# A change to a kernel

A Trainium2 kernel in Tile. Each change is traced through the code before it is run; then its result is given, and at the end why.

## The inputs

From the reference program:

~~~python
kernel_name = 'mk_adaln_d1_jaxref_r8_81eb31'
~~~

The reference program's inputs, by name, type and shape:

~~~text
L0_attn_x: float32 [32, 256, 128]
L0_attn_Wq: float32 [128, 128]
L0_attn_Wk: float32 [128, 128]
L0_attn_Wv: float32 [128, 256]
L0_attn_Wg: float32 [128, 256]
L0_attn_gk_w1: float32 [128, 16]
L0_attn_gk_w2: float32 [16, 128]
L0_attn_gk_b2: float32 [128]
L0_attn_g_norm_w: float32 [64]
L0_attn_Wo: float32 [256, 128]
L0_ffn_norm1_w: float32 [128]
L0_ffn_norm2_w: float32 [128]
L0_ffn_Wq: float32 [128, 128]
L0_ffn_Wdkv: float32 [64, 128]
L0_ffn_Wuk: float32 [128, 64]
L0_ffn_Wuv: float32 [128, 64]
L0_ffn_Wo: float32 [128, 128]
L0_ffn_ln_g: float32 [64]
L0_ffn_ln_b: float32 [64]
L0_ffn_gate_w: float32 [4, 128]
L0_ffn_gate_b: float32 [4]
L0_ffn_W1: float32 [4, 512, 128]
L0_ffn_b1: float32 [4, 512]
L0_ffn_W2: float32 [4, 128, 512]
L0_ffn_b2: float32 [4, 128]
L0_c: float32 [32, 128]
L0_wmod: float32 [128, 768]
~~~

## The kernel

This version passes the check below. Parts that the changes do not touch are left out, as marked.

~~~python
import sys
from contextlib import ExitStack, contextmanager
import concourse.bass as bass
import concourse.tile as tile
from concourse import mybir
from concourse._compat import with_exitstack
F32 = mybir.dt.float32
BF16 = mybir.dt.bfloat16
U32 = mybir.dt.uint32
AF = mybir.ActivationFunctionType
ALU = mybir.AluOpType
AX = mybir.AxisListType
PSUM = bass.MemoryType.PSUM
P = 128
L = 256
GH, GDK, GDV = 4, 32, 64
CH = 64
MID = 64
AH, AD = 16, 8
NE, FF = 4, 512
FC = FF // P
LAT = 64
NEG = -(2.0 ** 120)
T = 2 * L
NT = T // P
GROUPS = (3, 3, 3, 3, 2)
DENSE = 2
GT = max(GROUPS) * NT
NBLK = max(GROUPS) * NT + NE - 1
WROW = FF + FC * P + FC + P
ENGINES = ("PE", "DVE", "ACT", "POOL", "SP")
class Held:
    def __init__(self, kind, name, look, key):
        self.kind, self.name, self.look, self.key = kind, name, look, key
        self.reads, self.writes, self.left, self.real = [], [], 0, None
class View:
    def __init__(self, held, ap, steps=()):
        self.held, self.ap, self.steps = held, ap, steps
    def _then(self, f):
        return View(self.held, f(self.ap), self.steps + (f,))
    def __getitem__(self, k):
        return self._then(lambda a: a[k])
    def rearrange(self, *args, **kw):
        return self._then(lambda a: a.rearrange(*args, **kw))
    def unsqueeze(self, at):
        return self._then(lambda a: a.unsqueeze(at))
    def to_broadcast(self, shape):
        return self._then(lambda a: a.to_broadcast(shape))
    def bitcast(self, dt):
        return self._then(lambda a: a.bitcast(dt))
    @property
    def shape(self):
        return self.ap.shape
    def now(self):
        ap = self.held.real
        for f in self.steps:
            ap = f(ap)
        return ap
    def box(self):
        if self.held.whole:
            return None
        (row, n), *free = self.ap.ap
        size = 2 if self.ap.dtype == BF16 else 4
        p = self.ap.start_partition()
        lo = self.ap.offset - p * row
        return p, p + n, lo * size, (lo + sum(s * (k - 1) for s, k in free) + 1) * size
def meet(a, b):
    return a is None or b is None or (a[0] < b[1] and b[0] < a[1] and a[2] < b[3] and b[2] < a[3])
class Op:
    def __init__(self, key):
        self.key, self.ways, self.deps, self.helds, self.after = key, [], set(), [], []
        self.soon, self.apart, self.behind = False, 0, None
class Hand:
    def __init__(self, plan, engine, real):
        self.plan, self.engine, self.real = plan, engine, real
    def __getattr__(self, name):
        def call(*args, **kw):
            f = sys._getframe(1)
            self.plan.record(self.engine, getattr(self.real, name), name, args, kw, f.f_lineno)
        return call
class Plan:
    def __init__(self, nc, tc, kinds):
        self.nc, self.tc, self.kinds = nc, tc, kinds
        self.ops, self.key, self.step = [], 0.0, 0.0
        self.joined = self.choice = None
        self.soon, self.apart = False, 0
        self.also = [], []
        self.tensor = Hand(self, "PE", nc.tensor)
        self.vector = Hand(self, "DVE", nc.vector)
        self.scalar = Hand(self, "ACT", nc.scalar)
        self.gpsimd = Hand(self, "POOL", nc.gpsimd)
        self.sync = Hand(self, "SP", nc.sync)
    WAIT = {"PE": 300, "DVE": 300, "ACT": 300, "POOL": 0, "SP": 0}
    GAIN = 1.0
    TURN = 400
    def at(self, start, span, ops):
        self.key, self.step = start, span / ops
    def held(self, kind, name, look, whole=False):
        h = Held(kind, name, look, self.key)
        h.whole = whole
        return h
    def fixed(self, ap):
        h = Held(None, None, ap, self.key)
        h.whole, h.real = False, ap
        return View(h, ap)
    def token(self):
        h = Held(None, None, None, self.key)
        h.whole = True
        return View(h, None)
    @contextmanager
    def with_tokens(self, reads=(), writes=()):
        self.also = reads, writes
        yield
        self.also = [], []
    def tile(self, kind, shape, name, dt=F32):
        pool, full, slots, spare, whole, look = self.kinds[kind]
        view = View(self.held(kind, name, look, whole), look)
        if dt != F32:
            view = view.bitcast(dt)
        n = 1
        for k in shape[1:]:
            n *= k
        flat = view[0 : shape[0], 0:n]
        if len(shape) == 2:
            return flat
        names = "abcd"[: len(shape) - 1]
        return flat.rearrange(
            f"p ({' '.join(names)}) -> p {' '.join(names)}",
            **{c: k for c, k in zip(names[1:], shape[2:])},
        )
    def record(self, engine, call, name, args, kw, line, reads=None, writes=None, ns=None, land=0):
# ... lines 132 to 163 left out
    def port(self, engine, name, writes, reads):
        if engine == "POOL":
            return name not in ("memset", "iota", "dma_start")
        if engine != "DVE":
            return False
        def inside(v):
            return v.held.kind not in ("ps", "sc") and v.ap is not None
        tensors = [v for v in reads if inside(v) and v.ap.free_size() > 1]
        fast = name in ("tensor_scalar", "tensor_copy") and all(map(inside, (*writes, *reads)))
        return fast or (len(tensors) > 1 and name not in ("bn_stats", "bn_aggr"))
# ... lines 174 to 186 left out
            return 190 + n * {"affine_select": 0.9, "tensor_scalar": 5.2}.get(name, 2.1), 0
# ... lines 188 to 194 left out
        per = 1.94 if name == "tensor_tensor_scan" else 1.05
        return 150 + n * per + 60 * (pointers + (name == "stream_shuffle")), 0
    def new(self):
        op = Op(self.key)
        op.soon, op.apart = self.soon, self.apart
        self.key += self.step
        self.ops.append(op)
        return op
    @contextmanager
    def together(self, ns=None):
        op = self.joined = self.new()
        op.add = ns is None
        yield
        self.joined = None
        if ns is not None:
            op.ways[0][1] = ns
    @contextmanager
    def either(self):
        self.choice = self.new()
        yield
        self.choice = None
    def run(self, window):
# ... lines 217 to 231 left out
        for op in ops:
            for h in op.helds:
                if h.kind and h not in placed:
                    placed.add(h)
                    h.key, h.taken = op.key, False
                    queue[h.kind].append(h)
        for q in queue.values():
# ... lines 239 to 244 left out
        while len(order) < len(ops):
# ... lines 246 to 249 left out
            for op in ready:
# ... lines 251 to 257 left out
                for kind, hs in need.items():
                    fr = free[kind]
                    spare = self.kinds[kind][3]
                    if len(fr) < len(hs):
                        ok = False
                        break
                    if len(fr) - len(hs) < spare:
# ... lines 265 to 267 left out
                        if max(h.key for h in hs) > q[oldest[kind]].key + 1e-9 and len(hs) == 1:
                            ok = False
                            break
                    slot = max(slot, sorted(fr)[len(hs) - 1] + 60)
# ... lines 272 to 274 left out
                for way in op.ways:
# ... lines 276 to 279 left out
                    if op.apart:
                        t = max(t, last + op.apart)
                    for d in op.deps:
                        alike = d.engine == e and (e == "PE" or not d.land)
# ... lines 284 to 304 left out
            if op.apart:
                last = t
            op.way = way
            order.append(op)
            done.add(op)
            ready.remove(op)
            for h in op.helds:
# ... lines 312 to 325 left out
    def stuck(self, ready, free, queue):
        return "no instruction can go on: " + str([(op.key, op.ways[0][2][0][3]) for op in ready])
    def emit(self):
        def now(x):
            return x.now() if isinstance(x, View) else x
        for op in self.order:
            for call, args, kw, line in op.way[2]:
                for h in op.helds:
                    if h.kind and h.real is None:
                        pool, full, *_ = self.kinds[h.kind]
                        h.real = pool.tile(list(full), F32, tag=h.kind, name=h.name)
                with self.nc.source_location(__file__, line):
                    op.made = call(*(now(x) for x in args), **{k: now(x) for k, x in kw.items()})
            if op.behind is not None and op.behind not in op.deps:
                self.tc.add_manual_dep(
                    op.made.ins, op.behind.made.ins.name,
                    mybir.DependencyInfo(mybir.DependencyClass.Sync, mybir.DependencyReason.SCHED_ONLY),
                )
def bc(ap, at, n):
    out = ap.unsqueeze(at)
    shape = list(out.shape)
    shape[at] = n
    return out.to_broadcast(shape)
@with_exitstack
def adaln_block(ctx: ExitStack, tc: tile.TileContext, d, out):
    nc = tc.nc
    x_d = d["x"]
    B = x_d.shape[0]
    NSTEP = B // 2
    const = ctx.enter_context(tc.tile_pool(name="const", bufs=1))
    dram = ctx.enter_context(tc.tile_pool(name="dram", bufs=1, space=bass.MemoryType.DRAM))
    with tc.tile_pool(name="looks", bufs=1) as looks:
        look = looks.tile([P, 2048], F32, name="look")
    kinds = {}
    for kind, n, slots, spare in (
        ("wide", 2048, 8, 1), ("mid", 512, 34, 4), ("half", 256, 12, 3), ("small", 128, 12, 1),
        ("tiny", 64, 24, 2), ("w", WROW, 3, 0), ("sc", 2048, 1, 0), ("ps", 512, 4, 1),
    ):
        space = {"space": PSUM} if kind in ("sc", "ps") else {}
        pool = ctx.enter_context(tc.tile_pool(name="p_" + kind, bufs=slots, **space))
        kinds[kind] = (pool, [P, n], slots, spare, bool(space), look[:, 0:n])
    R = Plan(nc, tc, kinds)
    nc.scalar.preload_act_table_set("natural_log_exp_and_others")
    def keep(shape, name, dt=F32):
        return R.fixed(const.tile(list(shape), dt, name=name)[:])
    def load(name, shape, eng, key):
        R.at(key, 0.0, 1)
        t = keep(shape, "w_" + name)
        eng.dma_start(t, d[name])
        return t
    state = {}
    wmod = R.tile("wide", [P, 6 * P], "wmod")
    cT = load("cT", [P, B], R.sync, -9.0)
    R.at(-8.9, 0.02, 1)
    R.scalar.dma_start(wmod[:, 0 : 2 * P], d["wmod"][:, 0 : 2 * P])
    cs = keep([P, 1028], "w_consts")
    ident, bd, tri = cs[:, 0:128], cs[:, 128:384], cs[:, 384:512]
    cos, sin, jm = cs[:, 512:768], cs[:, 768:1024], cs[:, 1024:1028]
    for at, end, src, key, eng in (
        (0, 128, 0, -8.8, R.gpsimd), (128, 512, 512, -7.0, R.gpsimd), (512, 1028, 1408, -4.0, R.sync)
    ):
        R.at(key, 0.0, 1)
        eng.dma_start(cs[:, at:end], d["consts"][:, src : src + end - at])
    gk1T = load("gk1T", [16, P], R.sync, -8.0)
    gk2 = load("gk2", [16, P], R.scalar, -8.0)
    a_wkv = load("a_wkv", [P, P + L], R.scalar, -7.9)
    gkc = keep([P, 2], "gkc")
    R.at(-7.8, 0.001, 1)
    R.sync.dma_start(gkc[:, 0:1], d["gkb"].rearrange("o p -> p o"))
    R.vector.tensor_scalar(gkc[:, 1:2], gkc[:, 0:1], -1.0, None, ALU.mult)
    a_wg = load("a_wg", [P, L], R.gpsimd, -7.7)
    a_wq = load("a_wq", [P, P], R.scalar, -7.6)
    cols = load("cols", [P, 21], R.sync, -7.5)
    gnw, n1w, n2w = cols[:, 0:1], cols[:, 1:2], cols[:, 2:3]
    lncol = keep([P, 2], "lncol")
    R.at(-4.6, 0.01, 1)
    for k in range(2):
        R.gpsimd.dma_start(lncol[k * LAT : (k + 1) * LAT, :], d["cols"][0:LAT, 3:5])
    lng, lnb = lncol[:, 0:1], lncol[:, 1:2]
    R.at(-6.0, 0.01, 1)
    R.scalar.dma_start(wmod[:, 2 * P : 6 * P], d["wmod"][:, 2 * P : 6 * P])
    a_wo = load("a_wo", [P, 2, P], R.gpsimd, -5.0)
    f_wd = load("f_wd", [P, LAT], R.gpsimd, -4.5)
    f_wq = keep([P, P], "w_f_wq")
    R.at(-4.4, 0.01, 1)
    R.gpsimd.dma_start(f_wq, d["f_wq"][:, 0, :])
    f_wk, f_wv = keep([P, P], "w_f_wk"), keep([P, P], "w_f_wv")
    R.at(-4.3, 0.01, 1)
    for k in range(2):
        R.gpsimd.dma_start(f_wk[k * LAT : (k + 1) * LAT, :], d["f_wk"][:, k, :])
        R.gpsimd.dma_start(f_wv[k * LAT : (k + 1) * LAT, :], d["f_wv"])
    gw = load("gw", [P, NE], R.gpsimd, -3.0)
    R.at(-3.0, 0.0, 1)
    gbb = keep([P, NE], "gbb")
    R.gpsimd.dma_start(gbb, d["gb"].partition_broadcast(P))
    R.at(-2.5, 0.001, 1)
    f_wo = keep([P, 2, P], "f_wo")
    R.gpsimd.memset(f_wo, 0.0)
    for g in range(4):
        for i in range(2):
            r, hd = 32 * g + (AD + 1) * (1 - i), 4 * g + i
            for h in range(2):
                R.gpsimd.dma_start(
                    f_wo[r : r + AD, h, :], d["f_wo"][(hd + 2 * h) * AD : (hd + 2 * h + 1) * AD, :]
                )
    counted = []
    R.at(-5.0, 0.001, 1)
    for name, n, step, channel in (("blk", NBLK, 1, 0), ("jrow", GT, P, 0), ("pcol", 1, 1, NE)):
        t = keep([P, n], name)
        R.gpsimd.iota(
            t, [[step, n]], base=0, channel_multiplier=channel,
            allow_small_or_imprecise_dtypes=True,
        )
        counted.append(t)
    blk, jrow, pcol = counted
    def filled(shape, name, value, key, dt=F32):
        R.at(key, 0.0, 1)
        t = keep(shape, name, dt)
        R.gpsimd.memset(t, value)
        return t
    eps5 = filled([P, 1], "eps5", 1e-5, -9.0)
    eps6 = filled([P, 1], "eps6", 1e-6, -9.0)
    one = filled([P, 1], "one", 1.0, -9.0)
    cmask = keep([P, P], "cmask")
    R.at(-6.9, 0.001, 1)
    R.vector.tensor_scalar(cmask, tri, 0.0, None, ALU.is_ge)
    R.vector.tensor_sub(cmask, cmask, ident)
    R.vector.tensor_scalar(cmask, cmask, -1.0, 1.0, ALU.mult, ALU.add)
    headsum = keep([P, P], "headsum")
    R.at(-5.5, 0.001, 1)
    R.gpsimd.memset(headsum, 0.0)
    for k in range(2):
        part = slice(k * GDV, (k + 1) * GDV)
        R.gpsimd.memset(headsum[part, part], 1.0)
    pri = keep([P, NE], "pri")
    R.at(-3.0, 0.0, 1)
    for e in range(NE):
        R.gpsimd.memset(pri[:, e : e + 1], float(NE - e))
    before = filled([P, P], "before", 1.0, -3.0, BF16)
    R.gpsimd.affine_select(before, before, [[1, P]], ALU.is_gt, 0.0, base=0, channel_multiplier=-1)
    onesb = filled([P, P], "onesb", 1.0, -3.0, BF16)
    none = filled([P, NE], "none", 0.0, -3.0)
    zrow = filled([P, P], "zrow", 0.0, -2.5)
    R.at(-4.0, 0.001, 1)
    identb = keep([P, P], "identb", BF16)
    R.vector.tensor_copy(identb, ident)
    mask = keep([P, P], "mask", BF16)
    R.vector.tensor_copy(mask, tri)
    R.at(-3.5, 0.001, 1)
    selc = keep([P, 4], "selc")
    R.vector.tensor_reduce(
        selc, ident.rearrange("p (g x j) -> p j g x", g=4, j=4)[:, :, :, 0:2], AX.XY, ALU.add
    )
    sel = keep([P, 4, P], "sel", BF16)
    R.vector.tensor_copy(sel, bc(selc, 2, P))
    nmx = [filled([P, 2, 4, 32], f"nmx{b}", 0.0, -2.9, BF16) for b in range(2)]
    vms = []
    for k in range(2):
        vm = filled([P, NT, AH, 32], f"vm{k}", 0.0, -2.8 + k)
        pairs = vm.rearrange("p n (h i) c -> p (n h) (i c)", i=2)
        R.gpsimd.memset(pairs[:, :, 2 * AD + 1 : 2 * AD + 2], 1.0)
        R.gpsimd.memset(pairs[:, :, 32 + AD : 32 + AD + 1], 1.0)
        places = pairs[:, :, AD + 1 : AD + 47].rearrange("p n (i c) -> p n i c", c=23)
        vms.append((vm, places[:, :, :, 0:AD]))
    def ps(name):
        return R.tile("ps", [P, 512], name)
    def sc(name):
        return R.tile("sc", [P, 4, 512], name)
    def mm(n, cols):
        return n * (2 * max(116, 0.88 * cols) + 8)
    def mm4(n, cols):
        return n * 2 * max(140, 1.04 * cols)
    def mmb(n, cols):
        return n * (22 + 0.43 * cols)
    def rsqrt(v, n, eps, scale, name):
        r = R.tile("tiny", [P, n], name)
        R.scalar.activation(r, v, AF.Ln, bias=eps, scale=scale)
        R.scalar.activation(r, r, AF.Exp, scale=-0.5)
        return r
    def normalise(dst, src, name, times=1):
        s6 = R.tile("tiny", [P, NT, 6], f"s6{name}")
        mv = R.tile("tiny", [P, NT, 2], f"mv{name}")
# ... lines 508 to 512 left out
        nb = R.tile("tiny", [P, NT], f"nb{name}")
        R.vector.scalar_tensor_tensor(nb, mv[:, :, 0], -1.0, r, ALU.mult, ALU.mult)
        for i in range(NT):
            to, of = dst[:, i, :], src[:, i, :]
            if times > 1:
                to, of = to.rearrange("p (k f) -> p k f", k=times), bc(of, 1, times)
            mean, rs = mv[:, i, 0:1], r[:, i : i + 1]
            with R.either():
                R.vector.tensor_scalar(to, of, mean, rs, ALU.subtract, ALU.mult)
                R.scalar.activation(to, of, AF.Identity, bias=nb[:, i : i + 1], scale=rs)
    def rms_normalise(dst, src, name):
        sq = R.tile("small", [P, P], f"sq{name}")
        ss = R.tile("tiny", [P, NT], f"ss{name}")
        for i in range(NT):
            R.scalar.activation(sq, src[:, i, :], AF.Square, accum_out=ss[:, i : i + 1])
        r = rsqrt(ss, NT, eps6, 1.0 / P, f"rr{name}")
        for i in range(NT):
            with R.either():
                R.vector.tensor_scalar(dst[:, i, :], src[:, i, :], r[:, i : i + 1], None, ALU.mult)
                R.scalar.activation(dst[:, i, :], src[:, i, :], AF.Copy, scale=r[:, i : i + 1])
    def transposed(src, name, width=P):
        pt = ps(f"tp{name}")
        with R.together(20 + NT * 115):
            for i in range(NT):
                R.tensor.transpose(pt[0:width, i * P : (i + 1) * P], src[:, i, :], ident)
        return pt
    def add(out, a, b):
        with R.either():
            R.gpsimd.tensor_add(out, a, b)
            R.vector.tensor_add(out, a, b)
    def mul(out, a, b):
        with R.either():
            R.gpsimd.tensor_mul(out, a, b)
            R.vector.tensor_mul(out, a, b)
    def log_sigmoid(ls, z):
        R.scalar.activation(ls, z, AF.Abs)
        R.scalar.activation(ls, ls, AF.Exp, scale=-1.0)
        R.scalar.activation(ls, ls, AF.Ln, bias=one)
        R.vector.scalar_tensor_tensor(ls, z, 0.0, ls, ALU.min, ALU.subtract)
    saT, caT, w12 = keep([P, B], "saT"), keep([P, B], "caT"), keep([P, P], "w12")
    mod_d = dram.tile([B, 4 * P], F32, name="mod_d")
    R.at(-8.5, 0.001, 1)
    csl, scT = keep([P, B], "csl"), keep([P, B], "scT")
    log_sigmoid(csl, cT)
    R.scalar.activation(csl, csl, AF.Exp)
# ... lines 558 to 565 left out
    R.vector.tensor_copy(saT, modT_ps[:, 0:B])
    R.vector.tensor_scalar(caT, modT_ps[:, B : 2 * B], 1.0, None, ALU.add)
    R.at(-7.5, 0.001, 1)
    w12_ps = ps("w12")[:, 0:P]
    with R.together(mm(1, P)):
        R.tensor.matmul(w12_ps, lhsT=gk1T, rhs=gk2, start=True, stop=True)
    R.vector.tensor_copy(w12, w12_ps)
    R.at(-5.0, 0.001, 1)
    mod_ps = ps("mod")[0:B]
    with R.together(mm(1, 512)):
        R.tensor.matmul(mod_ps, lhsT=scT, rhs=wmod[:, 2 * P : 6 * P], start=True, stop=True)
    mrow = R.tile("mid", [B, 4, P], "mrow")
    for j in (0, 3):
        m = mod_ps[:, j * P : (j + 1) * P]
        mag = R.tile("small", [B, P], f"mag{j}")
        R.scalar.activation(mag, m, AF.Abs)
        sg = R.tile("small", [B, P], f"sg{j}")
        R.vector.tensor_scalar(sg, m, 0.0, 2.0, ALU.is_ge, ALU.mult)
        R.vector.tensor_scalar(sg, sg, -1.0, None, ALU.add)
        R.vector.scalar_tensor_tensor(mrow[:, j, :], mag, 0.25, sg, ALU.max, ALU.mult)
    R.vector.tensor_copy(mrow[:, 1, :], mod_ps[:, P : 2 * P])
    R.vector.tensor_scalar(mrow[:, 2, :], mod_ps[:, 2 * P : 3 * P], 1.0, None, ALU.add)
    mod_rows = R.token()
    with R.with_tokens(writes=(mod_rows,)):
        R.sync.dma_start(mod_d, mrow.rearrange("b k f -> b (k f)"))
    wtab = dram.tile([P * NE, WROW], F32, name="wtab")
    wrows = wtab.rearrange("(p e) f -> p e f", e=NE)
    table = [R.token() for _ in range(4)]
    for key, t, eng, to, src in (
        (0.5, table[0], R.sync, wrows[:, :, 0:FF], d["w1"]),
        (0.8, table[1], R.sync, wrows[:, :, FF : 2 * FF], d["w2"].rearrange("p e c f -> p e (c f)")),
        (0.2, table[2], R.gpsimd, wrows[:, :, 2 * FF : 2 * FF + FC],
         cols[:, 5:21].rearrange("p (e c) -> p e c", e=NE)),
# ... lines 599 to 601 left out
        with R.with_tokens(writes=(t,)):
            eng.dma_start(to, src)
    def fetch(s):
        xt = R.tile("mid", [P, NT, P], f"x{s}")
        R.sync.dma_start(
            xt.rearrange("p (b i) f -> p b i f", b=2),
            x_d[2 * s : 2 * s + 2].rearrange("b (i p) f -> p b i f", p=P),
        )
        state[s] = {"x": xt}
    def fetch_mod(s, name, k, n):
        mod = R.tile("half" if n == 1 else "mid", [P, 2, n, P], f"mod_{name}{s}")
        with R.with_tokens(reads=(mod_rows,)):
            R.sync.dma_start(
                mod.rearrange("p b k f -> p b (k f)"),
                mod_d[2 * s : 2 * s + 2, k * P : (k + n) * P].partition_broadcast(P),
            )
        return mod
    def gla(s):
        xt = state[s]["x"]
        ga = fetch_mod(s, "a", 0, 1)
        xh = R.tile("mid", [P, NT, P], f"xh{s}")
        normalise(xh, xt, f"a{s}")
        pt = transposed(xh, f"a{s}")
        hT = R.tile("mid", [P, T], f"hT{s}")
        for b in range(2):
            g = 2 * s + b
            with R.either():
                R.vector.tensor_scalar(
                    hT[:, b * L : (b + 1) * L], pt[:, b * L : (b + 1) * L],
                    caT[:, g : g + 1], saT[:, g : g + 1], ALU.mult, ALU.add,
                )
                R.scalar.activation(
# ... lines 634 to 639 left out
        ls = R.tile("mid", [P, T], f"ls{s}")
        R.scalar.activation(ls, z, AF.Abs, bias=gkc[:, 0:1])
        R.scalar.activation(ls, ls, AF.Exp, scale=-1.0)
        R.scalar.activation(ls, ls, AF.Ln, bias=one)
        low = R.tile("mid", [P, T], f"low{s}")
        R.scalar.activation(low, z, AF.Relu, bias=gkc[:, 1:2], scale=-1.0)
        upto = R.tile("mid", [P, NT, P], f"upto{s}")
# ... lines 647 to 651 left out
        dist = R.tile("mid", [P, NT, P], f"dist{s}")
# ... lines 653 to 656 left out
        eb = R.tile("mid", [P, T], f"eb{s}")
        R.scalar.activation(eb, flat, AF.Exp, scale=-1.0 / 16.0)
        kg = R.tile("mid", [P, T], f"kg{s}")
        R.scalar.activation(kg, flat, AF.Exp, scale=1.0 / 16.0)
        ed = R.tile("tiny", [P, 2], f"ed{s}")
# ... lines 662 to 665 left out
        val = [R.tile("mid", [P, 2, L], f"val{s}_{b}") for b in range(2)]
# ... lines 667 to 685 left out
        qg = R.tile("mid", [P, T], f"qg{s}")
        R.vector.scalar_tensor_tensor(qg, qT, GDK ** -0.5, eb, ALU.mult, ALU.mult)
        khT = R.tile("half", [P, 2, P], f"khT{s}")
# ... lines 689 to 698 left out
        kh = R.tile("half", [P, 2, P], f"kh{s}")
# ... lines 700 to 711 left out
        hst = R.tile("small", [P, 2, GDV], f"hst{s}")
        R.vector.tensor_mul(hst, u, bc(ed, 2, GDV))
        sig = [R.tile("mid", [P, T], f"sig{s}_{c}") for c in range(2)]
        for c in range(2):
            g_ps = ps(f"g{s}_{c}")
            with R.together(mm(1, 512)):
                R.tensor.matmul(
                    g_ps, lhsT=a_wg[:, c * P : (c + 1) * P], rhs=hT, start=True, stop=True
                )
            low = R.tile("mid", [P, T], f"glow{s}_{c}")
            R.scalar.activation(sig[c], g_ps, AF.Abs)
            R.scalar.activation(sig[c], sig[c], AF.Exp, scale=-1.0)
            R.scalar.activation(low, g_ps, AF.Relu, scale=-1.0)
            R.scalar.activation(sig[c], sig[c], AF.Ln, bias=one)
            add(sig[c], sig[c], low)
            R.scalar.activation(sig[c], sig[c], AF.Exp, scale=-1.0)
            R.vector.tensor_mul(sig[c], g_ps, sig[c])
        am = R.tile("wide", [P, GH, NT, P], f"am{s}")
        a_ps = sc(f"a{s}")
        with R.together(mm4(4, P)):
            for i in range(NT):
                for h in range(GH):
# ... lines 734 to 739 left out
        flat = am.rearrange("p h i t -> p (h i) t")
        R.scalar.copy(flat, a_ps.rearrange("p h (i t) -> p (h i) t", i=NT))
        R.gpsimd.affine_select(
            flat, flat, [[0, GH * NT], [1, P]], ALU.is_ge, 0.0, base=0, channel_multiplier=-1
        )
        oT = [R.tile("mid", [P, T], f"oT{s}_{c}") for c in range(2)]
        for c in range(2):
            o = ps(f"o{s}_{c}")
            with R.together(1.15 * mm(6, P)):
                for n in range(NT):
                    b, i = n // 2, n % 2
                    for k in range(2):
                        h = 2 * c + k
                        R.tensor.matmul(
                            o[k * GDV : (k + 1) * GDV, n * P : (n + 1) * P],
                            lhsT=val[b][:, i, h * GDV : (h + 1) * GDV], rhs=am[:, h, n, :],
                            start=(n == 0), stop=False, skip_group_check=True,
                        )
                for b in range(2):
                    n = 2 * b + 1
                    for k in range(2):
                        r = slice((2 * c + k) * GDK, (2 * c + k + 1) * GDK)
                        R.tensor.matmul(
                            o[k * GDV : (k + 1) * GDV, n * P : (n + 1) * P],
                            lhsT=hst[r, b, :], rhs=qg[r, n * P : (n + 1) * P],
                            start=False, stop=(b == 1), skip_group_check=True,
                        )
            osq = R.tile("mid", [P, T], f"osq{s}_{c}")
            R.scalar.activation(osq, o, AF.Square)
            ss = ps(f"oss{s}_{c}")
            with R.together(mm(1, 512)):
                R.tensor.matmul(ss, lhsT=headsum, rhs=osq, start=True, stop=True)
            r = R.tile("mid", [P, T], f"ro{s}_{c}")
            R.scalar.activation(r, ss, AF.Ln, bias=eps5, scale=1.0 / GDV)
            R.scalar.activation(r, r, AF.Exp, scale=-0.5)
            R.vector.scalar_tensor_tensor(oT[c], o, gnw, r, ALU.mult, ALU.mult)
            mul(oT[c], oT[c], sig[c])
        w_ps = ps(f"wo{s}")
        with R.together(mm(8, P)):
            for n in range(NT):
                for c in range(2):
# ... lines 781 to 784 left out
        x1 = R.tile("mid", [P, NT, P], f"x1{s}")
        for b in range(2):
            R.vector.tensor_mul(
                x1[:, 2 * b : 2 * b + 2, :],
                w_ps[:, b * L : (b + 1) * L].rearrange("p (i f) -> p i f", i=2),
                bc(ga[:, b, 0, :], 1, 2),
            )
        add(x1, x1, xt)
        state[s]["x1"] = x1
    def front(s):
        x1 = state[s]["x1"]
        mod = fetch_mod(s, "b", 1, 2)
        h2 = R.tile("mid", [P, NT, P], f"h2{s}")
        normalise(h2, x1, f"b{s}")
        h2v = h2.rearrange("p (b i) f -> p b i f", b=2)
        mul(h2v, h2v, bc(mod[:, :, 1, :], 2, 2))
        add(h2v, h2v, bc(mod[:, :, 0, :], 2, 2))
        xn = R.tile("mid", [P, NT, P], f"xn{s}")
        rms_normalise(xn, h2, f"b{s}")
        pt = transposed(xn, f"b{s}")
        xnT = R.tile("mid", [P, T], f"xnT{s}")
        with R.either():
            R.scalar.activation(xnT, pt, AF.Copy, scale=n1w)
            R.vector.tensor_scalar(xnT, pt, n1w, None, ALU.mult)
        def table(tab):
            return bc(tab, 1, 2)
        def halves(ap):
            return ap.rearrange("p (b t) -> p b t", b=2)
        l_ps = ps(f"lat{s}")
        with R.together(mm(4, LAT)):
            for i in range(NT):
                R.tensor.matmul(
# ... lines 817 to 819 left out
        lat = R.tile("mid", [P, NT, P], f"latn{s}")
        normalise(lat, l_ps[:, 0 : NT * LAT].rearrange("p (i f) -> p i f", i=NT), f"l{s}", 2)
        qm = R.tile("wide", [P, 4, T], f"qm{s}")
        q_ps = ps(f"q{s}")
        with R.together(mm(1, 512)):
            R.tensor.matmul(q_ps, lhsT=f_wq, rhs=xnT, start=True, stop=True)
        turned = R.tile("mid", [P, T], f"turn{s}")
        R.vector.stream_shuffle(turned, q_ps, [i ^ (AD // 2) for i in range(32)])
        part = R.tile("mid", [P, T], f"rotq{s}")
        R.vector.tensor_mul(halves(part), halves(q_ps), table(cos))
        mul(halves(turned), halves(turned), table(sin))
        add(qm[:, 3, :], part, turned)
        for j in range(4):
            with R.either():
                R.vector.tensor_scalar(qm[:, j, :], qm[:, 3, :], jm[:, j : j + 1], None, ALU.mult)
                R.scalar.activation(qm[:, j, :], qm[:, 3, :], AF.Copy, scale=jm[:, j : j + 1])
        pt = transposed(lat, f"l{s}")
        latT = R.tile("mid", [P, T], f"latT{s}")
        with R.either():
            R.vector.tensor_scalar(latT, pt, lng, lnb, ALU.mult, ALU.add)
            R.scalar.activation(latT, pt, AF.Identity, bias=lnb, scale=lng)
        kT = R.tile("mid", [P, T], f"akT{s}")
        k_ps = [ps(f"k{s}_{j}") for j in range(2)]
        rows = [slice(k * LAT, (k + 1) * LAT) for k in range(2)]
        with R.together(1.2 * mm(1, 512)):
            for j in range(2):
                R.tensor.matmul(
                    k_ps[j], lhsT=f_wk[rows[j], :], rhs=latT[rows[j], :], start=True, stop=True
                )
        part = R.tile("mid", [P, T], f"rotk{s}")
        R.vector.tensor_mul(halves(kT), halves(k_ps[0]), table(cos))
        R.vector.tensor_mul(halves(part), halves(k_ps[1]), table(sin))
        add(kT, kT, part)
        v_ps = [ps(f"v{s}_{j}") for j in range(2)]
        with R.together(1.4 * mm(2, P)):
            for i in range(2):
                for j in range(2):
                    n = 2 * j + i
                    R.tensor.matmul(
                        v_ps[j][:, i * P : (i + 1) * P],
                        lhsT=latT[rows[j], n * P : (n + 1) * P], rhs=f_wv[rows[j], :],
                        start=True, stop=True,
                    )
        vals = R.token()
        with R.with_tokens(reads=state.get(s - 2, {}).get("read", ()), writes=(vals,)):
            for j in range(2):
                v4 = v_ps[j][:, 0:L].rearrange("p (n i e) -> p n i e", i=2, e=AD)
                to = vms[s % 2][1][:, j * L // 16 : (j + 1) * L // 16]
                with R.either():
                    R.scalar.copy(to, v4)
                    R.vector.tensor_copy(to, v4)
        state[s].update(h2=h2, qm=qm, kT=kT, vals=vals)
    def core(s):
        h2, qm, kT, vals = (state[s][k] for k in ("h2", "qm", "kT", "vals"))
        vm = vms[s % 2][0]
        attT = [R.tile("mid", [P, 2, L], f"attT{s}_{b}") for b in range(2)]
        nm = [R.tile("tiny", [P, 2, 4, 4], f"nm{s}_{b}") for b in range(2)]
        read = []
        def masked_scores(b, qb, j0, per):
            n_k, t0 = qb + 1, b * L
            banks = sc(f"s{s}_{b}{qb}{j0}")
            with R.together(mm4(per, n_k * P) + mmb(4, per * P)):
                for g in range(4):
                    last = banks[:, g].rearrange("p (a c k) -> p a c k", a=per, c=n_k)[:, :, qb, :]
                    R.tensor.matmul(
                        last, lhsT=identb, rhs=bc(mask, 1, per), start=True, stop=False,
                        skip_group_check=True,
                    )
                for j in range(per):
                    for g in range(4):
                        r = slice(g * 32, g * 32 + 32)
                        R.tensor.matmul(
                            banks[:, g, j * n_k * P : (j + 1) * n_k * P],
                            lhsT=qm[r, j0 + j, t0 + qb * P : t0 + (qb + 1) * P],
                            rhs=kT[r, t0 : t0 + n_k * P],
                            start=False, stop=(j == per - 1), skip_group_check=True,
                        )
            R.vector.tensor_reduce(
                nm[b][:, qb, :, j0 : j0 + per], banks.rearrange("p g (a k) -> p g a k", a=per),
                AX.X, ALU.max, negate=True,
            )
        def turned_maxima(b):
            R.soon = True
            nx = nmx[b]
            was, now = state.get("nmx" + str(b), ()), R.token()
            with R.with_tokens(reads=was, writes=(now,)):
                R.vector.tensor_copy(nx[:, :, :, 0:4], nm[b])
                R.vector.tensor_tensor(nx[:, :, :, 4:8], nm[b], nx[:, :, :, 0:4], ALU.subtract)
            t_ps = R.tile("ps", [P, 1024], f"nt{s}_{b}", BF16)
            turned = R.token()
            with R.with_tokens(reads=(now,), writes=(turned,)), R.together(140):
                for qb in range(2):
                    R.tensor.transpose(
                        t_ps[:, qb * P : (qb + 1) * P], nx[:, qb].rearrange("p g r -> p (g r)"),
                        identb,
                    )
            state["nmx" + str(b)] = (turned,)
            nmT = R.tile("small", [P, L], f"nmT{s}_{b}", BF16)
            R.vector.tensor_copy(nmT, t_ps[:, 0:L])
            R.soon = False
            return nmT
        def probabilities(b, nmT, kb, j0):
            per, q0 = (2, 0) if kb == 0 else (4, P)
            t0, nq = b * L, L - q0
            banks = sc(f"t{s}_{b}{kb}{j0}")
            with R.together(mmb(per, nq // 2) + mm4(1, 500)):
                for j in range(per):
                    for g in range(4):
                        r = slice(g * 32, g * 32 + 8)
                        R.tensor.matmul(
                            banks[:, g, j * nq : (j + 1) * nq], lhsT=sel[r, j0 + j, :],
                            rhs=nmT[r, q0:L], start=(j == 0), stop=False, skip_group_check=True,
                        )
                for g in range(4):
                    r = slice(g * 32, g * 32 + 32)
                    R.tensor.matmul(
                        banks[:, g], lhsT=kT[r, t0 + kb * P : t0 + (kb + 1) * P],
                        rhs=qm[r, j0 : j0 + per, t0 + q0 : t0 + L],
                        start=False, stop=True, skip_group_check=True,
                    )
            pT = R.tile("wide", [P, 4, 512], f"pT{s}_{b}{kb}{j0}")
            R.scalar.activation(pT, banks, AF.Exp, scale=AD ** -0.5)
            part = pT.rearrange("p g (a q) -> p (g a) q", a=per)[:, :, 0:P]
            R.gpsimd.affine_select(
                part, part, [[0, 4 * per], [1, P]], ALU.is_ge, 0.0, base=0, channel_multiplier=-1
            )
            return pT
        def values(b, h, o, pair, later):
            done = R.token()
            with R.with_tokens(reads=(vals,), writes=(done,)), R.together(1.08 * (mm(2, L) + mm(2, P))):
                for kb in range(2):
                    for i in range(2):
                        for g in range(4):
# ... lines 953 to 957 left out
                            R.tensor.matmul(
                                o[32 * g : 32 * g + 32, h * L + q0 : (h + 1) * L],
                                lhsT=vm[:, 2 * b + kb, hd, :], rhs=rhs,
                                start=(h == 0 and kb == 0 and i == 0),
                                stop=(h == 1 and kb == 1 and i == 1), skip_group_check=True,
                            )
            read.append(done)
        def divided(b, o):
            sums = R.tile("mid", [P, 512], f"sums{s}_{b}")
            R.vector.stream_shuffle(sums, o, [8] * 9 + [17] * 9 + [8] * 14)
            R.scalar.activation(sums, sums, AF.Ln)
            R.scalar.activation(sums, sums, AF.Exp, scale=-1.0)
            R.vector.tensor_mul(
                attT[b], o.rearrange("p (h q) -> p h q", h=2),
                sums.rearrange("p (h q) -> p h q", h=2),
            )
        def attend(b, nmT):
            later = probabilities(b, nmT, 1, 0)
            pair = probabilities(b, nmT, 0, 0)
            o = ps(f"ao{s}_{b}")
            values(b, 0, o, pair, later)
            pair = probabilities(b, nmT, 0, 2)
            values(b, 1, o, pair, later)
            divided(b, o)
# ... lines 982 to 989 left out
        w_ps = ps(f"fo{s}")
        with R.together(mm(8, P)):
            for i in range(NT):
                for h in range(2):
# ... lines 994 to 998 left out
        x3 = R.tile("mid", [P, NT, P], f"x3{s}")
        R.vector.tensor_add(x3, w_ps.rearrange("p (i f) -> p i f", i=NT), h2)
        state[s].update(x3=x3, read=read)
    groups, sorted_rows = [], []
    for k in range(2):
        xs = dram.tile([NBLK * P, P], F32, name=f"xs{k}")
        zero = R.token()
        R.at(1.0 + 2 * k, 0.0, 1)
        with R.with_tokens(writes=(zero,)):
            R.gpsimd.dma_start(xs.rearrange("(b p) f -> p b f", p=P), bc(zrow, 1, NBLK))
        sorted_rows.append({"xs": xs, "was": [zero]})
    for g, n in enumerate(GROUPS):
        nb = n * NT + NE - 1
        groups.append({
            "first": sum(GROUPS[:g]), "n": n, "nb": nb, "rows": sorted_rows[g % 2], "x": [],
            "ys": dram.tile([nb * P, P], F32, name=f"ys{g}"),
        })
    assert sum(GROUPS) + DENSE == NSTEP
    def group_of(s):
        return next(g for g in groups if g["first"] <= s < g["first"] + g["n"])
    def gate(s):
        return fetch_mod(s, "g", 3, 1)[:, :, 0, :]
    def gated(s):
        x1, x3 = state[s]["x1"], state[s]["x3"]
        xn = R.tile("mid", [P, NT, P], f"xm{s}")
        rms_normalise(xn, x3, f"d{s}")
        pt = transposed(xn, f"d{s}")
        xT = R.tile("mid", [P, T], f"xmT{s}")
        with R.either():
            R.scalar.activation(xT, pt, AF.Copy, scale=n2w)
            R.vector.tensor_scalar(xT, pt, n2w, None, ALU.mult)
        g_ps = ps(f"gate{s}")
        with R.together(mm(4, NE)):
            for i in range(NT):
                R.tensor.matmul(
                    g_ps[:, i * NE : (i + 1) * NE], lhsT=xT[:, i * P : (i + 1) * P], rhs=gw,
                    start=True, stop=True,
                )
        lg = R.tile("tiny", [P, NT, NE], f"lg{s}")
        R.vector.tensor_add(
            lg, g_ps[:, 0 : NT * NE].rearrange("p (i e) -> p i e", i=NT), bc(gbb, 1, NT)
        )
        mx = R.tile("tiny", [P, NT], f"mx{s}")
        R.vector.tensor_reduce(mx, lg, AX.X, ALU.max)
        R.vector.tensor_tensor(lg, lg, bc(mx, 2, NE), ALU.is_equal)
        R.vector.tensor_mul(lg, lg, bc(pri, 1, NT))
        R.vector.tensor_reduce(mx, lg, AX.X, ALU.max)
        oh = R.tile("tiny", [P, NT, NE], f"oh{s}", BF16)
        R.vector.tensor_tensor(oh, lg, bc(mx, 2, NE), ALU.is_equal)
        base = R.tile("mid", [P, NT, P], f"base{s}")
        gb = gate(s)
        mul(
            base.rearrange("p (b i) f -> p b i f", b=2),
            x3.rearrange("p (b i) f -> p b i f", b=2), bc(gb, 2, 2),
        )
        add(base, base, x1)
        return xn, xT, oh, base, gb
    def route(s):
        g = group_of(s)
        k, n = s - g["first"], g["n"]
        if k == 0:
            g["oh"], g["slot"], g["count"] = [], [], none
        xn, _, oh, base, _ = gated(s)
        g["x"].append(xn)
        g["oh"].append(oh)
        r_ps = ps(f"rank{s}")[:, 0 : (NT + 1) * NE]
        with R.together(150):
            R.tensor.matmul(
                r_ps[:, 0 : NT * NE], lhsT=before, rhs=oh.rearrange("p i e -> p (i e)"),
                start=True, stop=False, skip_group_check=True,
            )
            for i in range(NT):
                R.tensor.matmul(
                    r_ps[:, (i + 1) * NE :], lhsT=onesb, rhs=bc(oh[:, i], 1, NT - i),
                    start=False, stop=(i == NT - 1), skip_group_check=True,
                )
        rank = R.tile("tiny", [P, NT + 1, NE], f"rank{s}")
        R.vector.tensor_add(
            rank, r_ps.rearrange("p (i e) -> p i e", e=NE), bc(g["count"], 1, NT + 1)
        )
        g["count"] = rank[:, NT]
        mine = R.tile("tiny", [P, NT, NE], f"mine{s}")
        R.vector.tensor_mul(mine, rank[:, 0:NT], oh)
        slot = R.tile("tiny", [P, NT], f"slot{s}")
        R.vector.tensor_reduce(slot, mine, AX.X, ALU.add)
        g["slot"].append(slot)
        kept = dram.tile([P, NT * P], F32, name=f"kept{s}")
        state[s].update(kept=kept, keeps=R.token())
        with R.with_tokens(writes=(state[s]["keeps"],)):
            R.sync.dma_start(kept, base.rearrange("p i f -> p (i f)"))
    def all_weights():
        w1 = R.tile("wide", [P, NE, FF], "w1")
        R.sync.dma_start(w1, d["w1"])
        w2 = R.tile("wide", [P, NE, FC, P], "w2")
        R.sync.dma_start(w2, d["w2"])
        b2 = R.tile("mid", [P, NE, P], "b2")
        R.sync.dma_start(
            b2.rearrange("p e f -> p (e f)"),
            d["b2"].rearrange("e f -> (e f)").partition_broadcast(P),
        )
        return w1, w2, b2
    def dense(s, w1, w2, b2):
        _, xT, oh, base, gb = gated(s)
        acc = R.tile("mid", [P, NT, P], f"acc{s}")
        for e in range(NE):
            ht = R.tile("wide", [P, FC, T], f"ht{s}_{e}")
            for c in range(FC):
                h_ps = ps(f"h{s}_{e}{c}")
                with R.together(mm(1, T)):
                    R.tensor.matmul(
                        h_ps, lhsT=w1[:, e, c * P : (c + 1) * P], rhs=xT, start=True, stop=True
                    )
                bias = cols[:, 5 + e * FC + c : 6 + e * FC + c]
                with R.either():
                    R.scalar.activation(ht[:, c], h_ps, AF.Relu, bias=bias)
                    R.vector.tensor_scalar(ht[:, c], h_ps, bias, 0.0, ALU.add, ALU.max)
            y_ps = ps(f"y{s}_{e}").rearrange("p (i f) -> p i f", i=NT)
            with R.together(mm(16, P)):
                for i in range(NT):
                    for c in range(FC):
# ... lines 1119 to 1122 left out
            y = acc if e == 0 else R.tile("mid", [P, NT, P], f"ye{s}_{e}")
            R.vector.tensor_add(y, y_ps, bc(b2[:, e, :], 1, NT))
            mul(y, y, bc(oh[:, :, e], 2, P))
            if e:
                add(acc, acc, y)
        for b in range(2):
            half = acc[:, 2 * b : 2 * b + 2, :]
            mul(half, half, bc(gb[:, b, :], 1, 2))
            add(half, half, base[:, 2 * b : 2 * b + 2, :])
            R.sync.dma_start(out[2 * s + b].rearrange("(i p) f -> p i f", p=P), half)
    def scatter(table, idx, src, pause, puts):
        nc.gpsimd.memset(pause, 0.0)
        now = nc.gpsimd.indirect_dma_start(
            out=table[:], out_offset=bass.IndirectOffsetOnAxis(ap=idx, axis=0),
            in_=src, in_offset=None,
        )
        for was in puts:
            tc.declare_no_dep(now.ins, was.ins, reason="places differ")
        puts.append(now)
        return now
    def take(out, table, idx):
        return nc.gpsimd.indirect_dma_start(
            out=out, out_offset=None, in_=table[:],
            in_offset=bass.IndirectOffsetOnAxis(ap=idx, axis=0),
        )
    def indirect(call, args, reads, writes, land):
        R.record(
            "POOL", call, "indirect", args, {}, sys._getframe(1).f_lineno, reads, writes, 960, land
        )
    def tables(g):
        n, nb = g["n"], g["nb"]
        s, nj = g["first"], g["n"] * NT
        def temp(name, shape, dt=F32):
            return R.tile("tiny", list(shape), f"{name}{s}", dt)
        over = temp("over", [P, NE, nj])
        R.vector.tensor_tensor(over, bc(g["count"], 2, nj), bc(jrow[:, 0:nj], 1, NE), ALU.is_gt)
        blocks = temp("blocks", [P, NE])
        R.vector.tensor_reduce(blocks, over, AX.X, ALU.add)
        end = temp("end", [P, NE])
        R.gpsimd.memset(end[:, 0:1], 0.0)
        for e in range(NE - 1):
            R.vector.tensor_add(end[:, e + 1 : e + 2], end[:, e : e + 1], blocks[:, e : e + 1])
        shift = temp("shift", [P, NE])
        R.vector.tensor_scalar(shift, end, float(P), None, ALU.mult)
        moved = temp("moved", [P, n, NT, NE])
        place = temp("place", [P, n, NT])
        yidx = temp("yidx", [P, n, NT], U32)
        filled = []
        puts = []
        for k in range(n):
            R.vector.tensor_mul(moved[:, k], g["oh"][k], bc(shift, 1, NT))
        R.vector.tensor_reduce(place, moved, AX.X, ALU.add)
        for k in range(n):
            R.vector.tensor_add(yidx[:, k], place[:, k], g["slot"][k])
        ge = temp("ge", [P, NE - 1, nb])
        R.vector.tensor_tensor(ge, bc(blk[:, 0:nb], 1, NE - 1), bc(end[:, 1:NE], 2, nb), ALU.is_ge)
        expert = temp("expert", [P, nb])
        R.vector.tensor_reduce(expert, ge.rearrange("p e b -> p b e"), AX.X, ALU.add)
        widx = temp("widx", [P, nb], U32)
        R.vector.tensor_scalar(widx, expert, 1.0, pcol, ALU.mult, ALU.add)
        pause = temp("pause", [P, 1])
        xs, was = g["rows"]["xs"], g["rows"]["was"]
        g["rows"]["was"] = []
        for k in range(n):
            for i in range(NT):
# ... lines 1188 to 1192 left out
                )
                filled.append(t)
        g.update(widx=widx, yidx=yidx, filled=filled, stored=[])
    def experts(g, start, span):
        s, nb = g["first"], g["nb"]
        R.at(start - 0.2, 0.1, 60)
        tables(g)
        for b in range(nb):
            R.at(start + span * b / nb, 0.1, 20)
            w = R.tile("w", [P, WROW], f"w{s}_{b}")
            idx = g["widx"][:, b : b + 1]
            indirect(lambda w, idx: take(w, wtab, idx), (w, idx), (idx, *table), (w,), 4500)
            x = R.tile("small", [P, P], f"xb{s}_{b}")
# ... lines 1206 to 1212 left out
            xT = R.tile("small", [P, P], f"xT{s}_{b}")
# ... lines 1214 to 1223 left out
            ht = R.tile("mid", [P, FC, P], f"ht{s}_{b}")
# ... lines 1225 to 1237 left out
            y = R.tile("small", [P, P], f"y{s}_{b}")
# ... lines 1239 to 1243 left out
    def finish(s):
        g = group_of(s)
        gb = gate(s)
        base = R.tile("mid", [P, NT, P], f"back{s}")
        with R.with_tokens(reads=(state[s]["keeps"],)):
            R.sync.dma_start(base.rearrange("p i f -> p (i f)"), state[s]["kept"])
        res = R.tile("mid", [P, NT, P], f"res{s}")
        R.apart = 4000
# ... lines 1252 to 1256 left out
        R.apart = 0
# ... lines 1258 to 1266 left out
        for part, start, span, n in (
            (gla, s - 2.3, 1.0, 100), (front, s - 1.15, 1.0, 65), (core, float(s), 1.0, 55),
        ):
# ... lines 1270 to 1293 left out
    same = (a[:, None] // CH) == (a[None, :] // CH)
    upto = same & (a[:, None] <= a[None, :])
    after = same & (a[:, None] > a[None, :])
    bd = (a[:, None] // GDK) == (np.arange(L)[None, :] // GDV)
    tri = np.where(a[None, :] <= a[:, None], 0.0, NEG)
# ... lines 1299 to 1301 left out
    cos, sin = np.cos(ang.astype(np.float64)), np.sin(ang.astype(np.float64))
    sin = np.where((a % AD < half)[:, None], -sin, sin)
    sc = AD ** -0.5
    jm = (a[:, None] // AD) % 4 == np.arange(4)[None, :]
    parts = [np.eye(P), upto / 16.0, after / 16.0, upto, bd, tri, cos * sc, sin * sc, cos, sin, jm]
    return np.ascontiguousarray(np.concatenate(parts, axis=1).astype(np.float32))
def kernel(**inputs):
# ... lines 1309 to 1313 left out
    def col(v):
        c = np.zeros((P, 1), v.dtype)
        c[: v.size, 0] = v
        return c
# ... lines 1318 to 1351 left out
    aps = {
        k[3:]: nc.dram_tensor(k, v.shape, mybir.dt.from_np(v.dtype), kind="ExternalInput").ap()
# ... lines 1354 to 1356 left out
    out = nc.dram_tensor("out_0", shape, F32, kind="ExternalOutput").ap()
# ... lines 1358 to 1362 left out
~~~

## The check

Each version is built for the chip and then run in the instruction-level simulator with its race detector on. The run must end, and the outputs must be finite and agree with the reference within bounds. A version can fail by a data race, a semaphore race, a deadlock, NaN or inf, wrong values, a read of memory that it has not written, or a refusal by the build. The simulator fills memory that was never written with NaN and refuses most reads of bytes that still belong to an earlier tile. Tile gives a tile its slot at its first write; tiles of one tag take their slots in the order in which the code first writes them, while other ready work may be reordered; a deadlock over slots is found when the kernel is built.

## Change 1, to the kernel above

~~~diff
--- before.py
+++ after.py
@@ -378,11 +378,11 @@
     cT = load("cT", [P, B], R.sync, -9.0)
     R.at(-8.9, 0.02, 1)
     R.scalar.dma_start(wmod[:, 0 : 2 * P], d["wmod"][:, 0 : 2 * P])
-    cs = keep([P, 1028], "w_consts")
-    ident, bd, tri = cs[:, 0:128], cs[:, 128:384], cs[:, 384:512]
-    cos, sin, jm = cs[:, 512:768], cs[:, 768:1024], cs[:, 1024:1028]
+    cs = keep([P, 644], "w_consts")
+    ident = cs[:, 0:128]
+    cos, sin, jm = cs[:, 128:384], cs[:, 384:640], cs[:, 640:644]
     for at, end, src, key, eng in (
-        (0, 128, 0, -8.8, R.gpsimd), (128, 512, 512, -7.0, R.gpsimd), (512, 1028, 1408, -4.0, R.sync)
+        (0, 128, 0, -8.8, R.gpsimd), (128, 644, 1408, -4.0, R.sync)
     ):
         R.at(key, 0.0, 1)
         eng.dma_start(cs[:, at:end], d["consts"][:, src : src + end - at])
@@ -414,7 +414,10 @@
     for k in range(2):
         R.gpsimd.dma_start(f_wk[k * LAT : (k + 1) * LAT, :], d["f_wk"][:, k, :])
         R.gpsimd.dma_start(f_wv[k * LAT : (k + 1) * LAT, :], d["f_wv"])
-    gw = load("gw", [P, NE], R.gpsimd, -3.0)
+    R.at(-3.0, 0.001, 1)
+    gw = keep([P, 32], "w_gw")
+    R.gpsimd.memset(gw, 0.0)
+    R.gpsimd.dma_start(gw[:, 0:NE], d["gw"])
     R.at(-3.0, 0.0, 1)
     gbb = keep([P, NE], "gbb")
     R.gpsimd.dma_start(gbb, d["gb"].partition_broadcast(P))
@@ -446,11 +449,6 @@
     eps5 = filled([P, 1], "eps5", 1e-5, -9.0)
     eps6 = filled([P, 1], "eps6", 1e-6, -9.0)
     one = filled([P, 1], "one", 1.0, -9.0)
-    cmask = keep([P, P], "cmask")
-    R.at(-6.9, 0.001, 1)
-    R.vector.tensor_scalar(cmask, tri, 0.0, None, ALU.is_ge)
-    R.vector.tensor_sub(cmask, cmask, ident)
-    R.vector.tensor_scalar(cmask, cmask, -1.0, 1.0, ALU.mult, ALU.add)
     headsum = keep([P, P], "headsum")
     R.at(-5.5, 0.001, 1)
     R.gpsimd.memset(headsum, 0.0)
@@ -469,8 +467,12 @@
     R.at(-4.0, 0.001, 1)
     identb = keep([P, P], "identb", BF16)
     R.vector.tensor_copy(identb, ident)
-    mask = keep([P, P], "mask", BF16)
-    R.vector.tensor_copy(mask, tri)
+    mask = filled([P, 4, P], "mask", 0.0, -3.5, BF16)
+    for g in range(4):
+        part = mask[g * 32 : g * 32 + 32]
+        R.gpsimd.affine_select(
+            part, part, [[-32, 4], [1, P]], ALU.is_ge, NEG, base=0, channel_multiplier=-1
+        )
     R.at(-3.5, 0.001, 1)
     selc = keep([P, 4], "selc")
     R.vector.tensor_reduce(
@@ -878,13 +880,16 @@
         def masked_scores(b, qb, j0, per):
             n_k, t0 = qb + 1, b * L
             banks = sc(f"s{s}_{b}{qb}{j0}")
-            with R.together(mm4(per, n_k * P) + mmb(4, per * P)):
-                for g in range(4):
-                    last = banks[:, g].rearrange("p (a c k) -> p a c k", a=per, c=n_k)[:, :, qb, :]
-                    R.tensor.matmul(
-                        last, lhsT=identb, rhs=bc(mask, 1, per), start=True, stop=False,
-                        skip_group_check=True,
-                    )
+            with R.together(mm4(per, n_k * P) + 16 * (3 + 4 * per)):
+                for c in range(4):
+                    for g in range(4):
+                        r = slice(g * 32, g * 32 + 32)
+                        last = banks[:, g].rearrange("p (a c k) -> p a c k", a=per, c=n_k)
+                        R.tensor.matmul(
+                            last[:, :, qb, c * 32 : c * 32 + 32], lhsT=mask[r, c, :],
+                            rhs=bc(identb[r, r], 1, per), start=(c == 0), stop=False,
+                            skip_group_check=True,
+                        )
                 for j in range(per):
                     for g in range(4):
                         r = slice(g * 32, g * 32 + 32)
@@ -1027,16 +1032,23 @@
         with R.either():
             R.scalar.activation(xT, pt, AF.Copy, scale=n2w)
             R.vector.tensor_scalar(xT, pt, n2w, None, ALU.mult)
-        g_ps = ps(f"gate{s}")
-        with R.together(mm(4, NE)):
+        t_ps = ps(f"gt{s}")[:, 0:P]
+        with R.together(280):
             for i in range(NT):
                 R.tensor.matmul(
-                    g_ps[:, i * NE : (i + 1) * NE], lhsT=xT[:, i * P : (i + 1) * P], rhs=gw,
+                    t_ps[32 * i : 32 * i + 32, :], lhsT=gw, rhs=xT[:, i * P : (i + 1) * P],
                     start=True, stop=True,
                 )
+        gt = R.tile("small", [P, P], f"gt{s}")
+        with R.either():
+            R.scalar.copy(gt, t_ps)
+            R.vector.tensor_copy(gt, t_ps)
+        g_ps = ps(f"gate{s}")[:, 0:P]
+        with R.together(130):
+            R.tensor.transpose(g_ps, gt, ident)
         lg = R.tile("tiny", [P, NT, NE], f"lg{s}")
         R.vector.tensor_add(
-            lg, g_ps[:, 0 : NT * NE].rearrange("p (i e) -> p i e", i=NT), bc(gbb, 1, NT)
+            lg, g_ps.rearrange("p (i e) -> p i e", i=NT)[:, :, 0:NE], bc(gbb, 1, NT)
         )
         mx = R.tile("tiny", [P, NT], f"mx{s}")
         R.vector.tensor_reduce(mx, lg, AX.X, ALU.max)
~~~

### Trace

1. The diff, hunk by hunk.
- Hunk 1: `cs` shrinks from 1028 to 644 columns; the names `bd` and `tri` disappear; `cos`, `sin`, `jm` move to 128:384, 384:640, 640:644; the middle DMA goes.
- Hunk 2: `gw` becomes [128, 32] fp32, memset to 0, then a DMA into columns 0:4.
- Hunk 3: `cmask` and its three vector ops are removed.
- Hunk 4: `mask` becomes [128, 4, 128] BF16, memset to 0, then four GpSimd `affine_select` calls on 32-partition slices with fill `NEG`.
- Hunk 5: in `masked_scores`, the 4 mask matmuls become 16 with K = 32, into the `sc` tile (4 banks).
- Hunk 6: the gate logits go through a new `ps` tile `gt`, a `small` tile `gt`, and a PE transpose into `g_ps`.

2. Hunk 1, the copy. The second DMA is `cs[:, 128:644]` from `consts[:, 1408 : 1408 + 516]`. By `parts`, the offsets are eye 0, three 128-wide tables to 512, `bd` 512:768, `tri` 768:896, scaled tables to 1408, `cos` 1408, `sin` 1664, `jm` 1920:1924. The end 1924 equals the width, and cos/sin/jm land at 128, 384, 640. Every column of `cs` is written.

3. Hunks 1 and 3, the removed names. Are `bd`, `tri` or `cmask` still read? In the printed lines `tri` is read only by the removed `cmask` op and the removed `tensor_copy(mask, tri)`. `bd` and `cmask` have no printed reader. In `gla`, `upto` is allocated and its writer is in lines 647 to 651, and the state `u` is formed in lines 700 to 711; both are left out. The heading says the omitted parts are untouched by the change, and `gla` is not named as partly left out among the deciding functions. The passing code spent a 256-column load on `bd` and three ops on `cmask`, so a reader in `gla` is a live risk: it would raise a name error while the kernel is traced. The printed lines neither show it nor exclude it, so it stays an open risk and not a finding. The removed ops carry no waits that others need, since only `cmask` depended on them.

4. Hunk 2. The memset covers all 32 columns and the DMA overwrites 0:4 of the same tile. Tile tracks that write-after-write and orders the DMA after the memset. `record` and `run`, which order the plan, are partly left out; `meet` reports overlap for byte boxes 0:128 and 0:16. Columns 4:32 hold zeros at first read.

5. Hunk 4, the values. The expression is `-32*c + q - p >= 0`, keep 0, else `NEG`. The needed value is 0 where query q >= key 32c + k, with k the row inside the slice. That requires p to count from the slice's first partition. If it counted absolute partitions, slice g = 1 would test q >= 32c + 32 + k and the mask would be shifted by 32g. The Trainium skill does not say how `affine_select` numbers channels; its page "DVE: scalar operands, raw-bit mode, write accounting and state across instructions" says only that the vector engine's channels count from the instruction's start partition. With relative counting, c = 0, k = 0 keeps all q; c = 3, k = 31 keeps only q = 127. This matches `tri[q, key] = 0 where key <= q`. `NEG` = -2^120 is exact in bf16. The slices start at 0, 32, 64, 96. What a shift would do: this mask only feeds the row maximum; rows q < 32g would get maximum about `NEG`, and the exp would overflow. The point remains a risk.

6. Hunk 5, the product. `lhsT=mask[r, c, :]` is [32, 128], `rhs=bc(identb[r, r], 1, per)` is [32, per, 32], both starting at partition 32g. The output [q, a, j] = sum over k of mask[k, c, q] * I[k, j] = mask[j, c, q], written at columns `c*32 + j` of key block `qb`. That is the earlier `tri[q, key]`. The products 0 * `NEG` are finite zeros.

7. Hunk 5, banks. Row tile g writes `banks[:, g]`, 512 fp32, one bank each. Can two row tiles write one bank at once? Bank g is written only from rows 32g, in the mask matmuls and in the score matmuls `r = slice(g * 32, g * 32 + 32)`. The four row tiles stay in four banks.

8. Hunk 5, written-bits. The Trainium skill page "PSUM — Partial Sum Buffer" states that a first matmul clears the bits of the whole bank on the quadrants it writes, and that later matmuls overwrite where the bit is clear and add where it is set. M = 128, so c = 0 clears bank g on all quadrants. Take qb = 1, per = 2, n_k = 2: c = 0 writes columns 128:160 and 384:416; c = 1 writes 160:192 and 416:448 with bits clear, so it overwrites; c = 3 ends at 256 and 512. The score matmul j = 0 covers 0:256, overwriting 0:128 and adding on 128:256. For qb = 0, per = 4: columns a*128 + 32c, all 512 set, scores add. Matmuls run in program order, so c = 0 precedes the rest in each bank. All 512 columns are written before `tensor_reduce`.

9. Hunk 6, the matmuls. `lhsT=gw` is [128, 32], rhs [128, 128], output `t_ps[32i : 32i + 32, :]` for i = 0..3, partitions 0, 32, 64, 96, columns 0:128 of one bank. These are column tiles over full K, in different quadrants; each `start=True` clears only its own quadrant. The printed `values` uses the same output starts `o[32 * g : 32 * g + 32]`, and the skill page on PSUM allows column tiles to share a bank. Row 32i + e holds logit e of token tile i; rows with e >= 4 are zero. All 128 × 128 are written.

10. Hunk 6, copy and transpose. `gt` is [128, 128] fp32 in `small` (128 columns), read from PSUM by ACT or DVE, both legal. The transpose gives `g_ps[t, 32i + e]`. The rearrange `p (i e) -> p i e` with i = 4 makes e = 32, and `[:, :, 0:NE]` picks the four logits. Shape [128, 4, 4] equals `lg`. fp32 data with fp32 `ident` and fp32 PSUM output agree.

11. Slots. `gated` now takes three `ps` tiles in a chain: `pt` is freed after `xT`, `t_ps` after `gt`, `g_ps` after `lg`. Each is released by a reader that needs no further `ps` slot, so at most one is held at a time by this chain. PSUM remains 4 + 4 banks. SBUF: `cs` loses 1536 B, `cmask` 512 B; `mask` gains 768 B, `gw` 112 B; a net fall of 1168 B per partition.

12. Weighing. No printed line gives a certain fault. The open risks are, in order met: a leftover reader of `bd` or `cmask` in the omitted part of `gla` (refusal at build), then the channel numbering of `affine_select` on slices (overflow to inf). The riskiest printed new access is the c > 0 mask matmul into a bank opened by another matmul; `start=(c == 0)` with disjoint columns and one bank per row tile closes it. On the printed lines the version is expected to pass, with real doubt from step 3.

Verdict before the run: it passes the check (chance of passing: 57 in 100).

### Result

The version passed the check. It also gave the right result on a Trainium2 chip.

## Why change 1 passed

A near version failed with a data race:

~~~text
PsumBankConflict: PSUM bank conflict (core 0): PE WRITE(s0_000_925) and the earlier PE WRITE(s0_000_925) both use PSUM bank 0, partitions 0-31, and nothing orders them: the earlier instruction is PE instruction #202 and engine PE is only synchronized with PE instructions through #196. PSUM collision: two Tensor Engine matmuls from different row tiles (stationary operands at SBUF partitions 0 and 32, tiling mode 32x128) write the same PSUM bank quadrant (partitions 0-127 and 0-127) without ordering. The PE array runs different row tiles of one tiling mode concurrently; on trn2 this is NRT error 1004 (PSUM_COLLISION) at 4 or more fp32 columns per matmul and silently wrong sums at 1-2 columns.
[cut]
~~~

From that version to this one:

~~~diff
--- before.py
+++ after.py
@@ -468,6 +468,10 @@
     identb = keep([P, P], "identb", BF16)
     R.vector.tensor_copy(identb, ident)
-    mask = filled([P, P], "mask", 0.0, -3.5, BF16)
-    R.gpsimd.affine_select(mask, mask, [[1, P]], ALU.is_ge, NEG, base=0, channel_multiplier=-1)
+    mask = filled([P, 4, P], "mask", 0.0, -3.5, BF16)
+    for g in range(4):
+        part = mask[g * 32 : g * 32 + 32]
+        R.gpsimd.affine_select(
+            part, part, [[-32, 4], [1, P]], ALU.is_ge, NEG, base=0, channel_multiplier=-1
+        )
     R.at(-3.5, 0.001, 1)
     selc = keep([P, 4], "selc")
@@ -878,12 +882,12 @@
             banks = sc(f"s{s}_{b}{qb}{j0}")
             with R.together(mm4(per, n_k * P) + 16 * (3 + 4 * per)):
-                for i in range(4):
-                    for k in range(4):
-                        c = (i + k) % 4
-                        r = slice(c * 32, c * 32 + 32)
-                        last = banks[:, (c - i) % 4].rearrange("p (a c k) -> p a c k", a=per, c=n_k)
+                for c in range(4):
+                    for g in range(4):
+                        r = slice(g * 32, g * 32 + 32)
+                        last = banks[:, g].rearrange("p (a c k) -> p a c k", a=per, c=n_k)
                         R.tensor.matmul(
-                            last[:, :, qb, r], lhsT=mask[r, :], rhs=bc(identb[r, r], 1, per),
-                            start=(i == 0), stop=False, skip_group_check=True,
+                            last[:, :, qb, c * 32 : c * 32 + 32], lhsT=mask[r, c, :],
+                            rhs=bc(identb[r, r], 1, per), start=(c == 0), stop=False,
+                            skip_group_check=True,
                         )
                 for j in range(per):
~~~

The most fragile place is the set of 16 mask matmuls in `masked_scores`. Each has K = 32, so it is a row tile, and each writes all 128 partitions of a bank. The deciding rule is in the message and in the Trainium skill page "PSUM — Partial Sum Buffer": matmuls from different row tiles of one tiling mode may run at once and must not write one bank quadrant without ordering. `r = slice(g * 32, g * 32 + 32)` with `last = banks[:, g]` keeps the rule: bank g is written only from rows 32g, in the mask and score matmuls alike. The [P, 4, P] `mask` allows this, since every 32-row slice holds all four key blocks, read as `mask[r, c, :]`.

The near version took rows from c and the bank from `(c - i) % 4`, which equals k. Bank 0 then got rows 0 at i = 0 and rows 32 at i = 1. That fits the message: bank 0, stationary operands at partitions 0 and 32, likely those two matmuls. By that page such a pair would collide on trn2 at 128 columns per matmul; the near version was not run on a chip.

The trace in hindsight. Step 7 decided it: one row tile per bank, the point on which the near version failed. Step 3 left open a reader of `bd`, `tri` or `cmask` in left-out lines of `gla`; the build shows there is none. Step 5 left open how `affine_select` numbers partitions on a slice; the right result in the simulator and on the chip supports counting from the slice's start. Step 4 rested on Tile's ordering, with `record` and `run` partly left out.

To carry over. When a full-K matmul into PSUM is split into K = 32 row tiles, list for each bank quadrant the start partitions of the stationary operands of one tiling mode that write it; it must be a single one unless the writes are ordered.
